# Three-layer compressed interaction network over gathered embeddings, with a top MLP

A Trainium2 kernel in raw Bass, and a series of changes to it. Each change is traced through the code, then its result is given.

Pool gathers embedding rows for 32 groups of 512 columns (8 batches of 4 groups), and the sync queue (for group 1 of the first batch the Scalar engine's queue) writes them to DRAM and reloads them as `x0_cols`; the sync queue also moves the shifted factors. The Vector engine forms pair products, which the Tensor engine multiplies by the folded first-layer weights into `X1_BANK`. For the second layer each 128-column tile passes through ten banks in a ring of five. The Scalar engine scales four of these banks and the Vector engine accumulates the other six into `terms`, which Pool's tree and the Vector engine's `reduce` turn into `x2`; the Tensor engine then sums `x2` against `x0_diag` for layer three. All engines run separate programs in one block, ordered only by counted semaphores, some of which start with credits; a three-layer MLP over the pooled results ends the kernel.

## The inputs

The reference program's inputs, by name, type and shape:

~~~text
dense_ctx: float32 [1024, 16]
ids: int32 [1024, 39]
tbl_0: float32 [12500, 16]
tbl_1: float32 [1250, 16]
tbl_2: float32 [1000, 16]
tbl_3: float32 [12500, 16]
tbl_4: float32 [12500, 16]
tbl_5: float32 [12500, 16]
tbl_6: float32 [125000, 16]
tbl_7: float32 [125000, 16]
tbl_8: float32 [125000, 16]
tbl_9: float32 [125000, 16]
tbl_10: float32 [1250, 16]
tbl_11: float32 [125000, 16]
tbl_12: float32 [1000, 16]
tbl_13: float32 [1000, 16]
tbl_14: float32 [125000, 16]
tbl_15: float32 [1000, 16]
tbl_16: float32 [1250, 16]
tbl_17: float32 [125000, 16]
tbl_18: float32 [12500, 16]
tbl_19: float32 [12500, 16]
tbl_20: float32 [1000, 16]
tbl_21: float32 [1000, 16]
tbl_22: float32 [125000, 16]
tbl_23: float32 [1250, 16]
tbl_24: float32 [1000, 16]
tbl_25: float32 [1250, 16]
tbl_26: float32 [1250, 16]
tbl_27: float32 [125000, 16]
tbl_28: float32 [12500, 16]
tbl_29: float32 [1250, 16]
tbl_30: float32 [125000, 16]
tbl_31: float32 [1000, 16]
tbl_32: float32 [12500, 16]
tbl_33: float32 [1000, 16]
tbl_34: float32 [1000, 16]
tbl_35: float32 [12500, 16]
tbl_36: float32 [125000, 16]
tbl_37: float32 [1250, 16]
tbl_38: float32 [1250, 16]
W_top1: float32 [400, 512]
b_top1: float32 [512]
W_top2: float32 [512, 256]
b_top2: float32 [256]
W_top3: float32 [256, 1]
L0_rec_f0: float32 [1521, 128]
L0_rec_f1: float32 [4992, 128]
L0_rec_f2: float32 [4992, 128]
~~~

## The kernel

This version passes the check below.

~~~python
from contextlib import ExitStack
import numpy as np
import concourse.bass as bass
from concourse import mybir
F32 = mybir.dt.float32
F32R = mybir.dt.float32r
U32 = mybir.dt.uint32
ALU = mybir.AluOpType
ACT = mybir.ActivationFunctionType
AX_X = mybir.AxisListType.X
P = 128
B, F, D, G = 1024, 39, 16, 128
H1, H2 = 512, 256
DENSE = 16
TB = P // D
TILES = 4
GCOLS = TILES * P
BATCH = P
GROUPS = BATCH * D // GCOLS
STEPS = GROUPS * TILES
NBATCH = B // BATCH
NGROUP = GROUPS * NBATCH
SHIFTS = F // 2 + 1
SPT = P // F
KT = -(-SHIFTS // SPT)
KR = SPT * F
FX = F + 1
CYCLIC = KR + KT - 1
FB = 4
BANKS = -(-F // FB)
RING = 5
ACT_BANKS = (0, 3, 5, 7)
NA = len(ACT_BANKS)
DVE_BANKS = tuple(q for q in range(BANKS) if q not in ACT_BANKS)
MACS = sum(min(FB, F - FB * q) for q in DVE_BANKS)
CHAINS = 2
TERMS = NA * FB
W1_CHUNKS = 3
S3_BANK, X1_BANK, MISC_BANK = 5, 6, 7
SPLIT = (0, 1, 2)
NS = len(SPLIT)
CIN1_ORDER = (0, 1, 3, 4, 5, 6, 2)
FIRST_AT, FIRST_BANK = (0, 0), 4
PRODUCTS = ((0, 1), (0, 3), (0, 5), (0, 7), (0, 9), (1, 1), (1, 3))
SCALARS = (1, 0)
S3_AT = 5
HIGHS = ((0, 2), (0, 4), (0, 7))
POOL_LOWS = {0: (0, 1), 1: (2,)}
CIN1 = ((1, 8), (2, 1), (2, 4), (2, 6), (2, 8), (3, 1), (3, 4))
STORE_X1, SPLIT_X1 = (3, 4), (3, 5)
CIN3 = (7, 8, 9)
L1_BANKS = ((6, 0, 1, 2), (3, 4, 0, 1))
L2_BANKS = ((6, 2), (3, 4))
L3_BANKS = (5, 2)
SAMPLES = P // GROUPS
FOUR = P // SAMPLES
FETCHES = -(-F // FOUR)
AHEAD = 3
TREE = (8, 4)
LEFT = TREE[-1]
REDUCE_AT = 9
def layout_constants():
    mask = (np.arange(P)[:, None] // D == np.arange(TB)[None, :]).astype(np.float32)
    return mask, np.eye(P, dtype=np.float32)
def grouped_ids(ids, sizes):
    padded = np.zeros((B, FETCHES * FOUR), ids.dtype)
    padded[:, :F] = ids
    base = np.zeros(FETCHES * FOUR, np.uint32)
    base[1:F] = np.cumsum(sizes)[:F - 1]
    grouped = padded.reshape(NBATCH, GROUPS, SAMPLES, FETCHES, FOUR).transpose(0, 4, 2, 1, 3)
    base = np.broadcast_to(base.reshape(FETCHES, FOUR).T[:, None, None, :], (FOUR, SAMPLES, GROUPS, FETCHES))
    return grouped.reshape(NBATCH, P, GROUPS * FETCHES), base.reshape(P, GROUPS * FETCHES)
def pair_rows():
    k, i, f = np.ogrid[:KT, :SPT, :F]
    g, h = (f - KT * i) % F, (f + k) % F
    apart = KT * i + k + 0 * f
    return g * F + h, h * F + g, apart
def cin_tower(nc, dense_ctx, ids, first_row, tables, w_top1, b_top1, w_top2, b_top2, w_top3,
              w0_pair, w0_mirror, f1, f2, c_mask, c_eye, rows, out):
    with ExitStack() as ctx:
        def sb(name, shape, dt=F32):
            return ctx.enter_context(nc.sbuf_tensor(name, shape, dt))
        def sem(name):
            return ctx.enter_context(nc.semaphore(name))
        w1_high = sb("w1_high", [P, F * G], F32R)
        w1_low = sb("w1_low", [P, F * G], F32R)
        w2 = sb("w2", [P, F, G])
        w0 = sb("w0", [KR, KT, G])
        w0_high = sb("w0_high", [KR, NS, G], F32R)
        w0_low = sb("w0_low", [KR, NS, G], F32R)
        mask = sb("mask", [P, TB])
        eye = sb("eye", [P, P])
        ids_now = sb("ids_now", [P, GROUPS * FETCHES], U32)
        x0_in = sb("x0_in", [P, 2, FETCHES, D])
        ids_base = sb("ids_base", [P, GROUPS * FETCHES], U32)
        row_at = sb("row_at", [P, GROUPS * FETCHES], U32)
        x0_cols = sb("x0_cols", [CYCLIC, BATCH * D])
        x0_first = sb("x0_first", [KR, 2, GCOLS])
        prods = sb("prods", [P, KT, GCOLS])
        prods_high = sb("prods_high", [KR, NS, GCOLS], F32R)
        prods_low = sb("prods_low", [KR, NS, GCOLS], F32R)
        x1_high = sb("x1_high", [P, 2, GCOLS], F32R)
        x1_low = sb("x1_low", [P, 2, GCOLS], F32R)
        x0_scal = sb("x0_scal", [P, 2, TILES, F])
        x0_diag = sb("x0_diag", [P, 2, TILES, TB, FX])
        terms = sb("terms", [P, 2, TERMS, G])
        x2 = sb("x2", [P, 2, G])
        s3 = sb("s3", [P, FX, BATCH])
        r1 = sb("r1", [P, B])
        r2 = sb("r2", [P, B])
        r3 = sb("r3", [P, B])
        wt1 = sb("wt1", [P, 3, H1])
        wt1_dense = sb("wt1_dense", [DENSE, H1])
        wt2 = sb("wt2", [P, H1 // P, H2])
        wt3 = sb("wt3", [P, H2 // P])
        bt1 = sb("bt1", [P, H1 // P])
        bt2 = sb("bt2", [P, H2 // P])
        dense_rows = sb("dense_rows", [P, NBATCH, DENSE])
        dense_t = sb("dense_t", [DENSE, B])
        w1_raw = s3[:, :, :].rearrange("p f b -> p (f b)")[:, 0:F * G]
        terms_flat = terms[:, :, :, :].rearrange("p a t g -> p (a t g)")
        w0_a, w0_b = (terms_flat[0:KR, i * KT * G:(i + 1) * KT * G] for i in range(2))
        h1 = terms_flat[:, 0:2 * H1 // P * 512].rearrange("p (h c n) -> p h c n", h=2, c=H1 // P)
        h2 = prods[:, 0:2 * H2 // P, :].rearrange("p (h c) n -> p h c n", h=2)
        y_row = x0_cols[0:1, 0:B]
        ps = ctx.enter_context(nc.psum_tensor("ps", [P, 8, 512], F32))
        s_ids = sem("ids_loaded")
        s_const = sem("constants_loaded")
        s_w1 = [sem(f"w1_loaded{c}") for c in range(W1_CHUNKS)]
        s_w0 = sem("w0_loaded")
        s_w2 = sem("w2_loaded")
        s_top = sem("mlp_weights_loaded")
        s_dense = sem("dense_loaded")
        s_gather = [sem(f"rows_gathered{i}") for i in range(2)]
        s_ones = sem("x0_diag_cleared")
        s_zero = sem("x0_diag_zeroed")
        s_fps = sem("first_factor_in_psum")
        s_w1h = sem("w1_high_ready")
        s_w1l = sem("w1_low_ready")
        s_w0s = sem("w0_folded")
        s_w0h = sem("w0_high_ready")
        s_w0l = sem("w0_low_ready")
        s_row = sem("rows_numbered")
        s_load = sem("x0_cols_loaded")
        s_put = sem("rows_put_by_table")
        s_first = [sem(f"first_factor_moved{i}") for i in range(2)]
        s_second = [sem(f"second_factor_moved{k}") for k in range(1, KT)]
        s_prod = sem("products_ready")
        s_high = sem("product_highs_ready")
        s_plow = sem("product_lows_by_pool")
        s_x1 = sem("x1_summed")
        s_x1h = sem("x1_high_ready")
        s_x1l = sem("x1_low_ready")
        s_r1 = sem("r1_ready")
        s_st = sem("scalars_turned")
        s_scal = sem("scalars_stored")
        s_y = sem("y_bank_ready")
        s_ya = sem("y_bank_scaled")
        s_mac = sem("macs_done")
        s_tree = sem("partial_adds")
        s_x2 = sem("x2_ready")
        s_diag = [sem(f"x0_diag_moved{i}") for i in range(2)]
        s_s3 = sem("s3_summed")
        s_s3e = sem("s3_stored")
        s_l3 = sem("r3_summed")
        s_r = sem("r2_r3_stored")
        s_den = sem("dense_turned")
        s_dene = sem("dense_stored")
        s_h1 = sem("h1_summed")
        s_h1e = sem("h1_stored")
        s_h2 = sem("h2_summed")
        s_h2e = sem("h2_stored")
        s_out = sem("y_summed")
        s_oute = sem("y_stored")
        s_done = sem("output_written")
        CREDIT_A, CREDIT_MAC, CREDIT_X2, CREDIT_S3, CREDIT_S3E, CREDIT_R = NA, MACS, 2, 2, 1, 1
        POOL_PARTS = [i for parts in POOL_LOWS.values() for i in parts]
        def low_ready(gf, i):
            return s_plow, (gf - 1) * len(POOL_PARTS) + POOL_PARTS.index(i) + 1
        def split_low(eng, gf, i):
            eng.wait_ge(s_high, (gf - 1) * NS + i + 1)
            eng.tensor_tensor(prods_low[:, i, :], prods[0:KR, SPLIT[i], :],
                              prods_high[:, i, :].bitcast(F32), ALU.subtract).then_inc(low_ready(gf, i)[0], 1)
        def banks_before(kind, n):
            t, q = divmod(n, BANKS)
            return t * len(kind) + sum(1 for k in kind if k < q)
        def macs_before(n):
            t, q = divmod(n, BANKS)
            return t * MACS + sum(min(FB, F - FB * k) for k in DVE_BANKS if k < q)
        def put(queue, bt, j):
            queue.wait_ge(s_gather[j % 2], (bt * (GROUPS // 2) + j // 2 + 1) * (16 * FETCHES))
            queue.dma_start(rows[j % GROUPS].rearrange("(n p) d -> p n d", p=P), x0_in[:, j % 2, :, :]).then_inc(s_put, 16)
        def load_cols(queue, gf, j):
            g = j % GROUPS
            queue.wait_ge(s_put, gf * 16 + 16)
            source = rows[g].rearrange("(f b) d -> f (b d)", b=SAMPLES)
            for i in range(SPT + 1):
                n = min(F, CYCLIC - i * F)
                queue.dma_start(x0_cols[i * F:i * F + n, g * GCOLS:(g + 1) * GCOLS], source[0:n, :]).then_inc(s_load, 16)
        def prologue_then_batches(eng, step, prologue, tail):
            prologue()
            for u in range(2):
                step(0, u, False)
            with eng.Fori(0, NBATCH - 1) as bt:
                for u in range(2, STEPS + 2):
                    step(bt, u, False)
            for u in range(2, STEPS):
                step(NBATCH - 1, u, True)
            tail(NBATCH - 1)
        block = ctx.enter_context(nc.Block())
        @block.sync
        def _(sp):
            sp.dma_start(ids_now[:, :], ids[0].bitcast(U32)).then_inc(s_ids, 16)
            sp.dma_start(ids_base[:, :], first_row[:, :]).then_inc(s_ids, 16)
            sp.dma_start(w0_a.rearrange("r (k m) -> r k m", m=G), w0_pair.rearrange("k r m -> r k m")) \
                .then_inc(s_w0, 16)
            sp.dma_start(w0_b.rearrange("r (k m) -> r k m", m=G), w0_mirror.rearrange("k r m -> r k m")) \
                .then_inc(s_w0, 16)
            f1_v = f1.rearrange("(f g) m -> g f m", g=G)
            n = F // W1_CHUNKS
            for c in range(W1_CHUNKS):
                sp.dma_start(w1_raw[:, c * n * G:(c + 1) * n * G].rearrange("p (f m) -> p f m", m=G),
                             f1_v[:, c * n:(c + 1) * n, :]).then_inc(s_w1[c], 16)
            def load_ids(bt):
                sp.wait_ge(s_row, bt)
                sp.dma_start(ids_now[:, :], ids[bt].bitcast(U32)).then_inc(s_ids, 16)
            def load_late():
                sp.dma_start(w2[:, :, :], f2.rearrange("(f g) m -> g f m", g=G)).then_inc(s_w2, 16)
                sp.dma_start(wt1[:, :, :], w_top1[0:3 * P, :].rearrange("(k p) n -> p k n", p=P)).then_inc(s_top, 16)
                sp.dma_start(wt1_dense[:, :], w_top1[3 * P:3 * P + DENSE, :]).then_inc(s_top, 16)
                sp.dma_start(wt2[:, :, :], w_top2.rearrange("(k p) n -> p k n", p=P)).then_inc(s_top, 16)
                sp.dma_start(wt3[:, :], w_top3[:, :]).then_inc(s_top, 16)
                sp.dma_start(bt1[:, :], b_top1[:, :]).then_inc(s_top, 16)
                sp.dma_start(bt2[:, :], b_top2[:, :]).then_inc(s_top, 16)
            def move_first(j):
                at = j % GROUPS * GCOLS
                for i in range(SPT):
                    row = -KT * i % F
                    sp.dma_start(x0_first[i * F:(i + 1) * F, j % 2, :], x0_cols[row:row + F, at:at + GCOLS]) \
                        .then_inc(s_first[j % 2], 16)
            def move_diag(gf, j):
                sp.wait_ge(s_scal, gf + 1)
                sp.wait_ge(s_s3, gf * TILES - TILES + CREDIT_S3)
                for b in range(TB):
                    rows = slice(b * D, (b + 1) * D)
                    sp.dma_start(x0_diag[rows, j % 2, :, b, 0:F], x0_scal[rows, j % 2, :, :]) \
                        .then_inc(s_diag[j % 2], 16)
            def move(gf, j):
                if j > 0:
                    sp.wait_ge(s_x1, gf)
                at = j % GROUPS * GCOLS
                for k in range(1, KT):
                    sp.dma_start(prods[0:KR, k, :], x0_cols[k:k + KR, at:at + GCOLS]).then_inc(s_second[k - 1], 16)
            def next_cols(gf, j):
                sp.wait_ge(s_load, gf * (16 * (SPT + 1)) + 16 * (SPT + 1))
                move_first(j)
            def feed(bt, j, more=True):
                gf = bt * GROUPS + j
                move(gf, j)
                if more:
                    put(sp, bt, j + 1)
                move_diag(gf, j)
                if more:
                    load_cols(sp, gf + 1, j + 1)
                    next_cols(gf + 1, j + 1)
            load_ids(1)
            put(sp, 0, 0)
            load_cols(sp, 0, 0)
            next_cols(0, 0)
            move(0, 0)
            next_cols(1, 1)
            move(1, 1)
            sp.wait_ge(s_ones, 1)
            sp.wait_ge(s_scal, 1)
            for b in range(TB):
                rows_b = slice(b * D, (b + 1) * D)
                sp.dma_start(x0_diag[rows_b, 0, :, b, 0:F], x0_scal[rows_b, 0, :, :]).then_inc(s_diag[0], 16)
            load_late()
            put(sp, 0, 2)
            move_diag(1, 1)
            load_cols(sp, 2, 2)
            next_cols(2, 2)
            for j in range(2, GROUPS + 1):
                feed(0, j)
            with sp.Fori(1, NBATCH - 1) as bt:
                load_ids(bt + 1)
                for j in range(1, GROUPS + 1):
                    feed(bt, j)
            for j in range(1, GROUPS):
                feed(NBATCH - 1, j, j < GROUPS - 1)
            for h in range(2):
                sp.wait_ge(s_oute, h + 1)
                sp.dma_start(out.rearrange("b o -> o b")[:, h * 512:(h + 1) * 512],
                             y_row[:, h * 512:(h + 1) * 512]).then_inc(s_done, 16)
            sp.wait_ge(s_done, 32)
        @block.gpsimd
        def _(pool):
            pool.sem_inc(s_x2, CREDIT_X2)
            def number_rows():
                pool.tensor_tensor(row_at[:, :], ids_now[:, :], ids_base[:, :], ALU.add).then_inc(s_row, 1)
            def gather(j, n):
                at = j % GROUPS * FETCHES + n
                pool.indirect_dma_start(
                    out=x0_in[:, j % 2, n, :], out_offset=None, in_=tables,
                    in_offset=bass.IndirectOffsetOnAxis(ap=row_at[:, at:at + 1], axis=0),
                ).then_inc(s_gather[j % 2], 16)
            def prologue():
                pool.wait_ge(s_ids, 32)
                number_rows()
                pool.wait_ge(s_row, 1)
                for j in range(AHEAD):
                    if j >= 2:
                        pool.wait_ge(s_put, 16 * (j - 1))
                    for n in range(FETCHES):
                        gather(j, n)
            def add_up(bt, u, front=True):
                gf = bt * GROUPS + u // TILES + 1
                if front:
                    for i in POOL_LOWS.get(u % TILES, ()):
                        split_low(pool, gf, i)
                t = terms[:, u % 2]
                pool.wait_ge(s_ya, bt * (STEPS * NA) + NA * (u + 1) + CREDIT_A)
                pool.wait_ge(s_mac, bt * (STEPS * MACS) + MACS * (u + 1) + CREDIT_MAC)
                for i, n in enumerate(TREE):
                    if i:
                        pool.wait_ge(s_tree, bt * (STEPS * len(TREE)) + len(TREE) * u + i)
                    nc.gpsimd.tensor_tensor(t[:, 0:n], t[:, 0:n], t[:, n:2 * n], ALU.add).then_inc(s_tree, 1)
            def gathers(u):
                t = u % TILES
                return range(FETCHES * t // TILES, FETCHES * (t + 1) // TILES)
            prologue()
            with pool.Fori(0, NBATCH - 1) as bt:
                for u in range(STEPS):
                    if u == TILES:
                        pool.wait_ge(s_ids, bt * 16 + 3 * 16)
                        pool.wait_ge(s_gather[1], (bt * (GROUPS // 2) + GROUPS // 2) * (16 * FETCHES))
                        number_rows()
                        pool.wait_ge(s_row, bt + 2)
                    if u % TILES == 0:
                        pool.wait_ge(s_put, (bt * GROUPS + u // TILES + AHEAD - 1) * 16)
                    add_up(bt, u)
                    for n in gathers(u):
                        gather(u // TILES + AHEAD, n)
            for u in range(STEPS):
                if u == 0:
                    pool.wait_ge(s_put, (NBATCH * GROUPS - 2) * 16)
                add_up(NBATCH - 1, u, u < STEPS - TILES)
                if u < TILES:
                    for n in gathers(u):
                        gather(u // TILES + AHEAD, n)
        @block.tensor
        def _(pe):
            pe.sem_inc(s_s3, CREDIT_S3)
            def turn_scalars(gf, j):
                pe.wait_ge(s_const, 16 * 2)
                pe.wait_ge(s_scal, gf)
                for t in range(TILES):
                    at = (j % GROUPS * TILES + t) * P
                    mm = nc.tensor.transpose(ps[:, MISC_BANK, t * F:(t + 1) * F],
                                             x0_cols[0:F, at:at + P], eye[0:F, 0:F])
                mm.then_inc(s_st, 1)
            def cin1(gf, k, first=False):
                order = range(KT) if first else CIN1_ORDER
                if k == order[0] and not first:
                    pe.wait_ge(s_prod, (gf + 1) * KT)
                if k in SPLIT and not first:
                    i = SPLIT.index(k)
                    pe.wait_ge(*low_ready(gf, i))
                    passes = ((w0_high[:, i, :], prods_high[:, i, :]), (w0_low[:, i, :], prods_high[:, i, :]),
                              (w0_high[:, i, :], prods_low[:, i, :]))
                else:
                    if first:
                        pe.wait_ge(s_prod, k + 1)
                    passes = ((w0[:, k, :], prods[0:KR, k, :]),)
                for n, (w, x) in enumerate(passes):
                    mm = nc.tensor.matmul(ps[:, X1_BANK, :], w, x, start=(k == order[0] and n == 0),
                                          stop=(k == order[-1] and n == len(passes) - 1))
                if k == order[-1]:
                    mm.then_inc(s_x1, 1)
            def cin2(bt, u, q, scalars_next):
                n = BANKS * u + q
                old = n - RING
                if old % BANKS in ACT_BANKS:
                    pe.wait_ge(s_ya, bt * (STEPS * NA) + banks_before(ACT_BANKS, old + 1) + CREDIT_A)
                else:
                    pe.wait_ge(s_mac, bt * (STEPS * MACS) + macs_before(old + 1) + CREDIT_MAC)
                if u % TILES == 0 and q == 0:
                    pe.wait_ge(s_x1h, bt * GROUPS + u // TILES + 1)
                    pe.wait_ge(s_x1l, bt * GROUPS + u // TILES + 1)
                par, at = u // TILES % 2, u % TILES * P
                width = min(FB, F - FB * q) * G
                y = ps[:, n % RING, 0:width]
                high = w1_high[:, q * FB * G:q * FB * G + width]
                low = w1_low[:, q * FB * G:q * FB * G + width]
                nc.tensor.matmul(y, x1_high[:, par, at:at + P], high, start=True, stop=False)
                nc.tensor.matmul(y, x1_high[:, par, at:at + P], low, start=False, stop=False)
                if scalars_next:
                    pe.wait_ge(s_load, (bt * GROUPS + u // TILES + 2) * (16 * (SPT + 1)))
                nc.tensor.matmul(y, x1_low[:, par, at:at + P], high, start=False, stop=True) \
                    .then_inc(s_y, 1)
            def sum_s3(bt, u):
                pe.wait_ge(s_x2, bt * STEPS + u - 1 + CREDIT_X2)
                j, t = divmod(u - 2, TILES)
                if t == 0:
                    pe.wait_ge(s_diag[j % 2], (bt * (GROUPS // 2) + j // 2 + 1) * (16 * TB))
                pe.wait_ge(s_s3e, bt * STEPS + u - 2 + CREDIT_S3E)
                nc.tensor.matmul(ps[:, S3_BANK, 0:TB * FX], x2[:, u % 2, :],
                                 x0_diag[:, j % 2, t].rearrange("p b f -> p (b f)"),
                                 start=True, stop=True).then_inc(s_s3, 1)
            def cin3(bt, lo, hi, scalars=NGROUP):
                if lo == 0:
                    pe.wait_ge(s_s3e, bt * STEPS + STEPS + CREDIT_S3E)
                    pe.wait_ge(s_scal, scalars)
                for f in range(lo, hi):
                    mm = nc.tensor.matmul(ps[:, MISC_BANK, 0:BATCH], w2[:, f, :], s3[:, f, :],
                                          start=(f == 0), stop=(f == F - 1))
                if hi == F:
                    mm.then_inc(s_l3, 1)
            def prologue():
                pe.wait_ge(s_const, 16 * 2)
                pe.wait_ge(s_dense, 16)
                for c in range(NBATCH // 4):
                    for i in range(4):
                        mm = nc.tensor.transpose(ps[0:DENSE, c, i * P:(i + 1) * P],
                                                 dense_rows[:, 4 * c + i, :], eye[:, :])
                    mm.then_inc(s_den, 1)
                pe.wait_ge(s_dene, NBATCH // 4)
                pe.wait_ge(s_load, 16 * (SPT + 1))
                turn_scalars(0, 0)
                pe.wait_ge(s_w0s, 1)
                for k in range(KT):
                    cin1(0, k, True)
                pe.wait_ge(s_w0h, NS)
                pe.wait_ge(s_w0l, NS)
                pe.wait_ge(s_w1h, W1_CHUNKS)
                pe.wait_ge(s_w1l, W1_CHUNKS)
            def step(bt, u, last):
                tile, j = u % TILES, u // TILES + 1
                front = not (last and j == GROUPS)
                gf = bt * GROUPS + j
                for q in range(BANKS):
                    scalars = front and (tile, q) == SCALARS
                    if (tile, q) == SCALARS and j == 2:
                        pe.wait_ge(s_r, bt * 2 + CREDIT_R)
                    cin2(bt, u, q, scalars)
                    if q == S3_AT and u >= 2:
                        sum_s3(bt, u)
                    if scalars:
                        turn_scalars(gf, j)
                    if front and (tile, q) in CIN1:
                        n = CIN1.index((tile, q))
                        cin1(gf, CIN1_ORDER[n])
                    if u == 1 and q == BANKS - 1:
                        pe.wait_ge(s_w2, 16)
                    if u == STEPS + 1 and q in CIN3:
                        part = CIN3.index(q)
                        cin3(bt, F * part // len(CIN3), F * (part + 1) // len(CIN3), gf + 1)
            def layer1(h):
                cols = slice(h * 512, (h + 1) * 512)
                terms1 = [(wt1_dense, dense_t)] + [(wt1[:, k, :], x) for k, x in enumerate((r1, r2, r3))]
                for c, bank in enumerate(L1_BANKS[h]):
                    if h == 0 and bank < RING:
                        pe.wait_ge(s_ya, NBATCH * STEPS * NA + CREDIT_A)
                        pe.wait_ge(s_mac, NBATCH * STEPS * MACS + CREDIT_MAC)
                    for k, (w, x) in enumerate(terms1):
                        mm = nc.tensor.matmul(ps[:, bank, :], w[:, c * P:(c + 1) * P], x[:, cols],
                                              start=(k == 0), stop=(k == len(terms1) - 1))
                    mm.then_inc(s_h1, 1)
            def layer2(h):
                for c, bank in enumerate(L2_BANKS[h]):
                    for k in range(H1 // P):
                        if c == 0:
                            pe.wait_ge(s_h1e, 4 * h + k + 1)
                        mm = nc.tensor.matmul(ps[:, bank, :], wt2[:, k, c * P:(c + 1) * P],
                                              h1[:, h, k, :], start=(k == 0), stop=(k == H1 // P - 1))
                    mm.then_inc(s_h2, 1)
            def layer3(h):
                for k in range(H2 // P):
                    pe.wait_ge(s_h2e, 2 * h + k + 1)
                    mm = nc.tensor.matmul(ps[0:1, L3_BANKS[h], :], wt3[:, k:k + 1], h2[:, h, k, :],
                                          start=(k == 0), stop=(k == H2 // P - 1))
                mm.then_inc(s_out, 1)
            def tail(bt):
                sum_s3(bt, STEPS)
                pe.wait_ge(s_r1, NGROUP)
                pe.wait_ge(s_top, 16 * 6)
                layer1(0)
                sum_s3(bt, STEPS + 1)
                layer2(0)
                cin3(bt, 0, F)
                layer3(0)
                pe.wait_ge(s_r, 2 * NBATCH + CREDIT_R)
                layer1(1)
                layer2(1)
                layer3(1)
            prologue_then_batches(pe, step, prologue, tail)
        @block.scalar
        def _(act):
            act.dma_start(eye[:, :], c_eye[:, :]).then_inc(s_const, 16)
            act.dma_start(mask[:, :], c_mask[:, :]).then_inc(s_const, 16)
            act.dma_start(dense_rows[:, :, :], dense_ctx.rearrange("(c p) k -> p c k", p=P)) \
                .then_inc(s_dense, 16)
            act.sem_inc(s_ya, CREDIT_A)
            act.sem_inc(s_s3e, CREDIT_S3E)
            act.sem_inc(s_r, CREDIT_R)
            def store_scalars(gf, j, guard):
                act.wait_ge(s_st, gf + 1)
                if guard:
                    act.wait_ge(s_mac, gf * (TILES * MACS) - TILES * MACS + CREDIT_MAC)
                    if j > 1:
                        act.wait_ge(s_s3, gf * TILES - 2 * TILES + 1 + CREDIT_S3)
                nc.scalar.activation(x0_scal[:, j % 2, :, :],
                                     ps[:, MISC_BANK, 0:TILES * F].rearrange("p (t f) -> p t f", f=F),
                                     ACT.Copy).then_inc(s_scal, 1)
            def store_first(bt, j, bank):
                act.wait_ge(s_first[j % 2], (bt * (GROUPS // 2) + j // 2 + 1) * (16 * SPT))
                if j > 0:
                    act.wait_ge(s_r1, bt * GROUPS + j)
                nc.scalar.activation(ps[0:KR, bank, :], x0_first[:, j % 2, :], ACT.Copy).then_inc(s_fps, 1)
            def split_high(gf, i):
                act.wait_ge(s_prod, gf * KT + SPLIT[i] + 1)
                nc.scalar.activation(prods_high[:, i, :], prods[0:KR, SPLIT[i], :], ACT.Copy).then_inc(s_high, 1)
            def store_x1(gf, j):
                act.wait_ge(s_x1, gf + 1)
                nc.scalar.activation(x1_high[:, j % 2, :], ps[:, X1_BANK, :], ACT.Copy).then_inc(s_x1h, 1)
            def scale(bt, u, q):
                if q == ACT_BANKS[0]:
                    act.wait_ge(s_x2, bt * STEPS + u - 1 + CREDIT_X2)
                    if u % TILES == 0:
                        act.wait_ge(s_scal, bt * GROUPS + u // TILES + 1)
                act.wait_ge(s_y, bt * (STEPS * BANKS) + BANKS * u + q + 1)
                for i in range(FB):
                    f = FB * q + i
                    op = nc.scalar.activation(
                        terms[:, u % 2, FB * ACT_BANKS.index(q) + i, :],
                        ps[:, (BANKS * u + q) % RING, i * G:(i + 1) * G], ACT.Copy,
                        scale=x0_scal[:, u // TILES % 2, u % TILES, f:f + 1])
                op.then_inc(s_ya, 1)
            def store_s3(bt, u):
                if u == 2:
                    act.wait_ge(s_r, bt * 2 + CREDIT_R)
                act.wait_ge(s_s3, bt * STEPS + u - 1 + CREDIT_S3)
                at = (u - 2) * TB
                nc.scalar.activation(s3[:, :, at:at + TB],
                                     ps[:, S3_BANK, 0:TB * FX].rearrange("p (b f) -> p f b", f=FX),
                                     ACT.Copy).then_inc(s_s3e, 1)
            def store_r(bt):
                act.wait_ge(s_s3e, bt * STEPS + STEPS + CREDIT_S3E)
                nc.scalar.activation(r2[:, bass.ds(bt * BATCH, BATCH)], s3[:, F, :], ACT.Copy).then_inc(s_r, 1)
                act.wait_ge(s_l3, bt + 1)
                nc.scalar.activation(r3[:, bass.ds(bt * BATCH, BATCH)], ps[:, MISC_BANK, 0:BATCH],
                                     ACT.Copy).then_inc(s_r, 1)
            def prologue():
                act.wait_ge(s_w0s, 1)
                for i, k in enumerate(SPLIT):
                    nc.scalar.activation(w0_high[:, i, :], w0[:, k, :], ACT.Copy).then_inc(s_w0h, 1)
                n = F // W1_CHUNKS * G
                for c in range(W1_CHUNKS):
                    act.wait_ge(s_w1[c], 16)
                    nc.scalar.activation(w1_high[:, c * n:(c + 1) * n], w1_raw[:, c * n:(c + 1) * n],
                                         ACT.Copy).then_inc(s_w1h, 1)
                for c in range(NBATCH // 4):
                    act.wait_ge(s_den, c + 1)
                    nc.scalar.activation(dense_t[:, c * 512:(c + 1) * 512], ps[0:DENSE, c, :],
                                         ACT.Copy).then_inc(s_dene, 1)
                store_scalars(0, 0, False)
                store_first(0, 0, FIRST_BANK)
                act.wait_ge(s_put, 16)
                act.wait_ge(s_load, 16 * (SPT + 1))
                put(act, 0, 1)
                load_cols(act, 1, 1)
                store_x1(0, 0)
            def step(bt, u, last):
                tile, j = u % TILES, u // TILES + 1
                front = not (last and j == GROUPS)
                gf = bt * GROUPS + j
                for q in range(BANKS):
                    if q in ACT_BANKS:
                        scale(bt, u, q)
                    if front and (tile, q) == FIRST_AT:
                        store_first(bt, j, X1_BANK)
                    if q == S3_AT + 1 and u >= 2:
                        store_s3(bt, u)
                    if front and (tile, q) == SCALARS:
                        store_scalars(gf, j, True)
                    if front and (tile, q) in HIGHS:
                        split_high(gf, HIGHS.index((tile, q)))
                    if front and (tile, q) == STORE_X1:
                        store_x1(gf, j)
                if u == STEPS + 1:
                    store_r(bt)
            def store_h1(h):
                for c, bank in enumerate(L1_BANKS[h]):
                    act.wait_ge(s_h1, 4 * h + c + 1)
                    nc.scalar.activation(h1[:, h, c, :], ps[:, bank, :], ACT.Relu,
                                         bias=bt1[:, c:c + 1]).then_inc(s_h1e, 1)
            def store_h2(h):
                for c, bank in enumerate(L2_BANKS[h]):
                    act.wait_ge(s_h2, 2 * h + c + 1)
                    nc.scalar.activation(h2[:, h, c, :], ps[:, bank, :], ACT.Relu,
                                         bias=bt2[:, c:c + 1]).then_inc(s_h2e, 1)
            def store_y(h):
                act.wait_ge(s_out, h + 1)
                nc.scalar.activation(y_row[:, h * 512:(h + 1) * 512], ps[0:1, L3_BANKS[h], :],
                                     ACT.Copy).then_inc(s_oute, 1)
            def tail(bt):
                store_s3(bt, STEPS)
                store_h1(0)
                store_s3(bt, STEPS + 1)
                store_h2(0)
                store_r(bt)
                store_y(0)
                store_h1(1)
                store_h2(1)
                store_y(1)
            prologue_then_batches(act, step, prologue, tail)
        @block.vector
        def _(dve):
            dve.sem_inc(s_mac, CREDIT_MAC)
            def multiply(bt, j, k, bank):
                if k == 0:
                    dve.wait_ge(s_fps, bt * GROUPS + j + 1)
                else:
                    dve.wait_ge(s_second[k - 1], (bt * GROUPS + j + 1) * 16)
                at = j % GROUPS * GCOLS
                second = prods[0:KR, k, :] if k else x0_cols[0:KR, at:at + GCOLS]
                nc.vector.tensor_tensor(prods[0:KR, k, :], second, ps[0:KR, bank, :], ALU.mult) \
                    .then_inc(s_prod, 1)
            def split_x1(gf, j):
                dve.wait_ge(s_x1h, gf + 1)
                nc.vector.tensor_tensor(x1_low[:, j % 2, :], ps[:, X1_BANK, :],
                                        x1_high[:, j % 2, :].bitcast(F32), ALU.subtract).then_inc(s_x1l, 1)
                nc.vector.tensor_reduce(r1[:, bass.ds(gf * (GCOLS // D), GCOLS // D)],
                                        ps[:, X1_BANK, :].rearrange("p (b d) -> p b d", d=D),
                                        AX_X, ALU.add).then_inc(s_r1, 1)
            def reduce(bt, u):
                dve.wait_ge(s_tree, bt * (STEPS * len(TREE)) + len(TREE) * (u + 1))
                dve.wait_ge(s_s3, bt * STEPS + u - 1 + CREDIT_S3)
                nc.vector.tensor_reduce(x2[:, u % 2], terms[:, u % 2, 0:LEFT, :].rearrange("p t g -> p g t"),
                                        AX_X, ALU.add).then_inc(s_x2, 1)
            def mac(bt, u, q):
                if q == DVE_BANKS[0]:
                    dve.wait_ge(s_ya, bt * (STEPS * NA) + NA * u + 1 + CREDIT_A)
                    if u % TILES == 0:
                        dve.wait_ge(s_scal, bt * GROUPS + u // TILES + 1)
                dve.wait_ge(s_y, bt * (STEPS * BANKS) + BANKS * u + q + 1)
                done = macs_before(q)
                for i in range(min(FB, F - FB * q)):
                    f, n = FB * q + i, done + i
                    acc = terms[:, u % 2, n % CHAINS, :]
                    y = ps[:, (BANKS * u + q) % RING, i * G:(i + 1) * G]
                    x0 = x0_scal[:, u // TILES % 2, u % TILES, f:f + 1]
                    if n >= CHAINS:
                        dve.wait_ge(s_mac, bt * (STEPS * MACS) + MACS * u + n - CHAINS + 1 + CREDIT_MAC)
                    nc.vector.scalar_tensor_tensor(out=acc, in0=y, scalar=x0, in1=acc, op0=ALU.mult,
                                                   op1=ALU.add).then_inc(s_mac, 1)
            def prologue():
                diag = x0_diag[:, :, :, :, :].rearrange("p a t b f -> p (a t) b f")
                nc.vector.memset(diag[:, :, :, :], 0.0).then_inc(s_zero, 1)
                dve.wait_ge(s_zero, 1)
                dve.wait_ge(s_const, 16 * 2)
                nc.vector.tensor_copy(diag[:, :, :, F], mask[:, :].unsqueeze(1).to_broadcast([P, 2 * TILES, TB])) \
                    .then_inc(s_ones, 1)
                dve.wait_ge(s_w0, 32)
                nc.vector.tensor_tensor(w0[:, :, :].rearrange("r k m -> r (k m)"), w0_a, w0_b, ALU.add) \
                    .then_inc(s_w0s, 1)
                dve.wait_ge(s_w0h, NS)
                for i, k in enumerate(SPLIT):
                    nc.vector.tensor_tensor(w0_low[:, i, :], w0[:, k, :], w0_high[:, i, :].bitcast(F32),
                                            ALU.subtract).then_inc(s_w0l, 1)
                n = F // W1_CHUNKS * G
                for c in range(W1_CHUNKS):
                    dve.wait_ge(s_w1h, c + 1)
                    nc.vector.tensor_tensor(w1_low[:, c * n:(c + 1) * n], w1_raw[:, c * n:(c + 1) * n],
                                            w1_high[:, c * n:(c + 1) * n].bitcast(F32), ALU.subtract) \
                        .then_inc(s_w1l, 1)
                for k in range(KT):
                    multiply(0, 0, k, FIRST_BANK)
                split_x1(0, 0)
            def step(bt, u, last):
                tile, j = u % TILES, u // TILES + 1
                front = not (last and j == GROUPS)
                gf = bt * GROUPS + j
                for q in range(BANKS):
                    if q in DVE_BANKS:
                        mac(bt, u, q)
                    if q == REDUCE_AT and u > 0:
                        reduce(bt, u - 1)
                    if front and (tile, q) in PRODUCTS:
                        multiply(bt, j, PRODUCTS.index((tile, q)), X1_BANK)
                    if front and (tile, q) == SPLIT_X1:
                        split_x1(gf, j)
            prologue_then_batches(dve, step, prologue, lambda bt: reduce(bt, STEPS - 1))
TOP = ("W_top1", "b_top1", "W_top2", "b_top2", "W_top3")
def kernel(**inputs):
    import concourse.bacc as bacc
    from concourse.bass_utils import run_bass_kernel_spmd
    rows, mirror, apart = pair_rows()
    f0 = np.asarray(inputs["L0_rec_f0"])
    w0_pair = np.zeros((KT, SPT, F, G), f0.dtype)
    w0_mirror = np.zeros((KT, SPT, F, G), f0.dtype)
    there, mirrored = apart < SHIFTS, (apart < SHIFTS) & (apart > 0)
    w0_pair[there] = f0[rows[there]]
    w0_mirror[mirrored] = f0[mirror[mirrored]]
    c_mask, c_eye = layout_constants()
    tables = [np.asarray(inputs[f"tbl_{f}"]) for f in range(F)]
    ids, first_row = grouped_ids(np.asarray(inputs["ids"]), [len(t) for t in tables])
    named = {"dense_ctx": inputs["dense_ctx"], "ids": ids, "first_row": first_row,
             "tables": np.concatenate(tables, axis=0)}
    named |= {name: inputs[name] for name in TOP}
    for name in ("b_top1", "b_top2", "W_top3"):
        named[name] = np.asarray(inputs[name]).reshape(-1, P).T
    named |= {"w0_pair": w0_pair.reshape(KT, KR, G), "w0_mirror": w0_mirror.reshape(KT, KR, G),
              "f1": inputs["L0_rec_f1"], "f2": inputs["L0_rec_f2"],
              "c_mask": c_mask, "c_eye": c_eye}
    nc = bacc.Bacc("TRN2", target_bir_lowering=False, num_devices=1)
    arrays, ap = {}, {}
    for name, x in named.items():
        a = np.ascontiguousarray(x)
        arrays["in_" + name] = a
        ap[name] = nc.dram_tensor("in_" + name, a.shape, mybir.dt.from_np(a.dtype), kind="ExternalInput").ap()
    out = nc.dram_tensor("out_y", (B, 1), F32, kind="ExternalOutput").ap()
    rows = nc.dram_tensor("x0_rows", (GROUPS, FETCHES * P, D), F32, kind="Internal").ap()
    cin_tower(nc, ap["dense_ctx"], ap["ids"], ap["first_row"], ap["tables"],
              *[ap[name] for name in TOP], ap["w0_pair"], ap["w0_mirror"], ap["f1"], ap["f2"],
              ap["c_mask"], ap["c_eye"], rows, out)
    r = run_bass_kernel_spmd(nc, [arrays], core_ids=[0])
    return r.results[0]["out_y"]
~~~

## The check

Each version is built for the chip and then run in the instruction-level simulator with its race detector on. The run must end, and the outputs must be finite and agree with the reference within bounds. A version can fail by a data race (a PSUM bank conflict among them), a semaphore race, a deadlock, NaN or inf, wrong values, a read of memory that it has not written, or a refusal by the build. The simulator fills memory that was never written with NaN and refuses most reads of bytes that still belong to an earlier tile.

## Change 1, to the kernel above

~~~diff
--- before.py
+++ after.py
@@ -56,9 +56,7 @@
 FOUR = P // SAMPLES
 FETCHES = -(-F // FOUR)
 AHEAD = 3
-TREE = (8, 4)
-LEFT = TREE[-1]
-REDUCE_AT = 9
+TREE = (8, 4, 2)
 def layout_constants():
     mask = (np.arange(P)[:, None] // D == np.arange(TB)[None, :]).astype(np.float32)
     return mask, np.eye(P, dtype=np.float32)
@@ -325,6 +323,9 @@
                     if i:
                         pool.wait_ge(s_tree, bt * (STEPS * len(TREE)) + len(TREE) * u + i)
                     nc.gpsimd.tensor_tensor(t[:, 0:n], t[:, 0:n], t[:, n:2 * n], ALU.add).then_inc(s_tree, 1)
+                pool.wait_ge(s_tree, bt * (STEPS * len(TREE)) + len(TREE) * (u + 1))
+                pool.wait_ge(s_s3, bt * STEPS + u - 1 + CREDIT_S3)
+                nc.gpsimd.tensor_tensor(x2[:, u % 2], t[:, 0], t[:, 1], ALU.add).then_inc(s_x2, 1)
             def gathers(u):
                 t = u % TILES
                 return range(FETCHES * t // TILES, FETCHES * (t + 1) // TILES)
@@ -633,11 +634,6 @@
                 nc.vector.tensor_reduce(r1[:, bass.ds(gf * (GCOLS // D), GCOLS // D)],
                                         ps[:, X1_BANK, :].rearrange("p (b d) -> p b d", d=D),
                                         AX_X, ALU.add).then_inc(s_r1, 1)
-            def reduce(bt, u):
-                dve.wait_ge(s_tree, bt * (STEPS * len(TREE)) + len(TREE) * (u + 1))
-                dve.wait_ge(s_s3, bt * STEPS + u - 1 + CREDIT_S3)
-                nc.vector.tensor_reduce(x2[:, u % 2], terms[:, u % 2, 0:LEFT, :].rearrange("p t g -> p g t"),
-                                        AX_X, ALU.add).then_inc(s_x2, 1)
             def mac(bt, u, q):
                 if q == DVE_BANKS[0]:
                     dve.wait_ge(s_ya, bt * (STEPS * NA) + NA * u + 1 + CREDIT_A)
@@ -684,13 +680,11 @@
                 for q in range(BANKS):
                     if q in DVE_BANKS:
                         mac(bt, u, q)
-                    if q == REDUCE_AT and u > 0:
-                        reduce(bt, u - 1)
                     if front and (tile, q) in PRODUCTS:
                         multiply(bt, j, PRODUCTS.index((tile, q)), X1_BANK)
                     if front and (tile, q) == SPLIT_X1:
                         split_x1(gf, j)
-            prologue_then_batches(dve, step, prologue, lambda bt: reduce(bt, STEPS - 1))
+            prologue_then_batches(dve, step, prologue, lambda bt: None)
 TOP = ("W_top1", "b_top1", "W_top2", "b_top2", "W_top3")
 def kernel(**inputs):
     import concourse.bacc as bacc
~~~

The final reduction of `terms` into `x2` moves from `reduce` on the Vector engine to `add_up` on the Pool engine, where `TREE` gains a level and one more addition writes `x2`. Two things are to be checked: whether Pool's new wait on `s_s3` is always met without needing work queued behind it, and whether `s_tree` and `s_x2` counts match every wait on them.

`sum_s3(bt, u)` makes increment number 16·bt + u − 1 of `s_s3` beyond `CREDIT_S3` = 2, and it reads `x2[:, u % 2]` of tile u − 2. Pool's new wait asks for 16·bt + u + 1, which is exactly that sum. On the Tensor engine it stands at bank 5 of step u, ahead of `cin2` for banks 6 to 9. Just before, Pool waits for all 23 macs of tile u, among them bank 9's, and the Trainium skill's page "TensorE: Matmul & The Clock Gate" says matmuls complete in program order. The `s_s3` count is therefore there when Pool asks. Tiles 0 and 1 of batch 0 need only 1 and 2, which the credit covers.

`TREE` has three entries, so `s_tree` rises by 3 per tile. The waits are 48·bt + 3u + 1, 48·bt + 3u + 2 and, after the loop, 48·bt + 3(u + 1), one before each addition but the first. Sixteen terms become 8, 4 and 2, and `t[:, 0]` plus `t[:, 1]` is the full sum. `s_x2` rises once per tile to 2 + 128 = 130, the last count that `sum_s3(7, 17)` requires, and `scale` reuses a half of `terms` only after that half's addition.

Verdict: it passes the check.

Result: the version passed the check.

## Change 2, on top of change 1

~~~diff
--- before.py
+++ after.py
@@ -56,7 +56,9 @@
 FOUR = P // SAMPLES
 FETCHES = -(-F // FOUR)
 AHEAD = 3
-TREE = (8, 4, 2)
+TREE = (8, 4)
+LEFT = TREE[-1]
+REDUCE_AT = 9
 def layout_constants():
     mask = (np.arange(P)[:, None] // D == np.arange(TB)[None, :]).astype(np.float32)
     return mask, np.eye(P, dtype=np.float32)
~~~

`TREE` goes back to two levels and the constants `LEFT` and `REDUCE_AT` return, while `add_up` keeps its last addition of `t[:, 0]` and `t[:, 1]` into `x2`. Two things are to be checked: whether `t[:, 0]` and `t[:, 1]` together hold all `TERMS` partial sums when `x2` is written, and whether the `s_tree` waits match `len(TREE)` increments per tile.

`TERMS` is 16. With `TREE = (8, 4)` Pool adds slots 8 to 15 onto 0 to 7, then slots 4 to 7 onto 0 to 3. Four partial sums remain: slot s has been folded into slot s mod 4. The next line adds only `t[:, 0]` and `t[:, 1]` into `x2[:, u % 2]`, and no line reads the sums left in `t[:, 2]` and `t[:, 3]`; `LEFT` and `REDUCE_AT` return without any user.

The Scalar engine stores bank 0, 3, 5 and 7 into slots 0–3, 4–7, 8–11 and 12–15, feature 4q + i at position i. The two ignored slots thus hold features 2, 14, 22, 30 and 3, 15, 23, 31. The Vector engine's macs go to slots 0 and 1 alone, so these eight of 39 features are missing from every `x2`.

`s_tree` rises by 2 per tile, and the waits are 32·bt + 2u + 1 and 32·bt + 2(u + 1), so the counts agree and every engine runs on. The short `x2` goes through `sum_s3` into `s3`, then into `r2`, `r3` and the MLP, and the output is wrong.

Verdict: it gives wrong values.

Result: the version gave wrong values.

~~~text
output 0 (1024, 1): relative error 5.541e-01 (under 2e-2 is asked for); farthest at (715, 0): 1.6680643558502197 for -7.583794116973877
~~~

## Change 3, to the kernel above

~~~diff
--- before.py
+++ after.py
@@ -690,7 +690,7 @@
                         multiply(bt, j, PRODUCTS.index((tile, q)), X1_BANK)
                     if front and (tile, q) == SPLIT_X1:
                         split_x1(gf, j)
-            prologue_then_batches(dve, step, prologue, lambda bt: reduce(bt, STEPS - 1))
+            prologue_then_batches(dve, step, prologue, lambda bt: None)
 TOP = ("W_top1", "b_top1", "W_top2", "b_top2", "W_top3")
 def kernel(**inputs):
     import concourse.bacc as bacc
~~~

The Vector engine's tail no longer calls `reduce(bt, STEPS - 1)`; the calls to `reduce` inside `step` stay. Two things are to be checked: whether `s_x2` still reaches the count that `sum_s3(bt, STEPS + 1)` waits for in the Tensor engine's tail, and whether `x2` holds the last tile's sum before `h1` overwrites its half of `terms`.

Inside `step`, `reduce(bt, u - 1)` is called for every u above 0. The Vector engine runs u = 1 once, u = 2 to 17 in seven loop trips, and u = 2 to 15 for the last batch: 1 + 112 + 14 = 127 calls. With `CREDIT_X2` = 2, `s_x2` ends at 129. The tail call was the one for tile 15 of batch 7. `sum_s3(bt, STEPS + 1)` waits for 7·16 + 17 − 1 + 2 = 130, and no instruction on any queue is left to add one.

The Tensor engine stops there, after `layer1(0)` and before `layer2(0)`. `s_s3` stays at 2 + 127 = 129, so the Scalar engine, after `store_h1(0)`, stops in `store_s3(bt, STEPS + 1)`, which needs 130. `store_y(0)` lies behind it, so the sync queue never gets `s_oute` at 1.

As to `x2`: tile 15's sum is never written, and `x2[:, 1]` keeps tile 13's. `terms[:, 1]` is the half that `h1[:, 1]` would cover, but `store_h1(1)` is behind the stopped wait. What fails is the count; the program deadlocks.

Verdict: it deadlocks.

Result: the version deadlocked.

~~~text
DeadlockException: Deadlock detected!
simulate(): machine quiescent with 17 timeline(s) still parked — deadlock:
  core 0 I-3234: parked on SemWait { wait: SyncWait { sync_type: semaphore, id: 143, ant_name: Some("x2_ready"), wait_mode: sem_ge_imm, wait_value: Some(130), wait_reg: None }, receive_overhead_ns: 12 }
  core 0 I-4493: parked on SemWait { wait: SyncWait { sync_type: semaphore, id: 146, ant_name: Some("s3_summed"), wait_mode: sem_ge_imm, wait_value: Some(130), wait_reg: None }, receive_overhead_ns: 8 }
  core 0 I-4495: parked on DeviceAcquire { device: Engine { engine: Activation, component: WAIT_STAGE }, role: OTHER, parts: DeviceParts { mask: 65535, mode: 0 } }
  core 0 I-4497: parked on DeviceAcquire { device: Engine { engine: Activation, component: WAIT_STAGE }, role: OTHER, parts: DeviceParts { mask: 65535, mode: 0 } }
[cut]
~~~

## Change 4, to the kernel above

~~~diff
--- before.py
+++ after.py
@@ -684,8 +684,6 @@
                 for q in range(BANKS):
                     if q in DVE_BANKS:
                         mac(bt, u, q)
-                    if q == REDUCE_AT and u > 0:
-                        reduce(bt, u - 1)
                     if front and (tile, q) in PRODUCTS:
                         multiply(bt, j, PRODUCTS.index((tile, q)), X1_BANK)
                     if front and (tile, q) == SPLIT_X1:
~~~

The call to `reduce(bt, u - 1)` is removed from the Vector engine's `step`, and the call in its tail stays. Two things are to be checked: whether `s_x2` rises once per tile beyond `CREDIT_X2`, as the waits in `scale` and `sum_s3` require, and whether the tail's `reduce` finds its `s_tree` and `s_s3` counts reached.

`s_x2` has two sources: `pool.sem_inc(s_x2, CREDIT_X2)` gives 2, and each `reduce` gives 1. Without the call in `step`, the only `reduce` left is in the Vector engine's tail, after all eight batches. Steps 0 and 1 get by, since `scale` asks there for 1 and 2. At step 2, bank 0, `scale` waits for 2 − 1 + 2 = 3, and the Scalar engine stops with `s_x2` at 2.

By then `s_ya` holds its credit of 4 plus four per step, 12. The Vector engine reaches `mac(0, 2, 1)`, whose first wait is `NA * u + 1 + CREDIT_A` = 13. That increment is the Scalar engine's bank 0 of step 2, behind the wait on `s_x2`. The increment of `s_x2` is in the Vector engine's tail, behind this `mac`. The circle is closed.

The tail's `reduce` would need `s_tree` at 256 and `s_s3` at 128. Pool stops at tile 2, which needs `s_ya` at 16, so neither count is reached. That call alone would also raise `s_x2` only to 3 of the 130 required. The program deadlocks in step 2.

Verdict: it deadlocks.

Result: the version deadlocked.

~~~text
DeadlockException: Deadlock detected!
simulate(): machine quiescent with 11 timeline(s) still parked — deadlock:
  Core 0: DVE waits for ACT, ACT waits for DVE.
  The program has branches, so an instruction said to be still to come may never run.
  Core 0: DVE is stuck at I-7351 (FusedRegOps, just before kernel.py:655): y_bank_scaled (Sem140) is 12 and must be >= 13. ACT I-3436 (Activation, kernel.py:534) would add 1, but comes 4 instructions after I-7332, where ACT is stuck; 119 more instructions would add to it.
  Core 0: ACT is stuck at I-7332 (FusedRegOps, just before kernel.py:534): x2_ready (Sem143) is 2 and must be >= 3. DVE I-7270 (TensorReduce, kernel.py:639) would add 1, but comes 1297 instructions after I-7351, where DVE is stuck.
[cut]
~~~

## Change 5, on top of change 1

~~~diff
--- before.py
+++ after.py
@@ -340,6 +340,8 @@
                     if u % TILES == 0:
                         pool.wait_ge(s_put, (bt * GROUPS + u // TILES + AHEAD - 1) * 16)
                     add_up(bt, u)
+                    if u == TILES:
+                        pool.wait_ge(s_row, bt + 2)
                     for n in gathers(u):
                         gather(u // TILES + AHEAD, n)
             for u in range(STEPS):
@@ -566,10 +568,6 @@
                                          ACT.Copy).then_inc(s_dene, 1)
                 store_scalars(0, 0, False)
                 store_first(0, 0, FIRST_BANK)
-                act.wait_ge(s_put, 16)
-                act.wait_ge(s_load, 16 * (SPT + 1))
-                put(act, 0, 1)
-                load_cols(act, 1, 1)
                 store_x1(0, 0)
             def step(bt, u, last):
                 tile, j = u % TILES, u // TILES + 1
~~~

The Scalar engine's prologue loses its waits on `s_put` and `s_load` and its calls to `put` and `load_cols` for group 1, and Pool gains a wait on `s_row` after `add_up`. Two things are to be checked: whether group 1 is still put and loaded before `next_cols(1, 1)` waits on `s_load`, and whether `row_at` is complete before the following `gather` calls.

Before `next_cols(1, 1)` the sync queue issues `put(sp, 0, 0)` and `load_cols(sp, 0, 0)`: one transfer on `s_put`, 16, and `SPT + 1` = 4 on `s_load`, 64. Group 1's pair was issued by the Scalar engine's prologue, and those lines are gone. `next_cols(1, 1)` waits for `s_load` at 64 + 64 = 128. The next `load_cols` on any queue is group 2's, further down the same sync queue, so the sync queue stops at 64 for good.

`move_first(1)` sits behind that wait, so `s_first[1]` stays 0. In step 0 the Scalar engine's `store_first(0, 1, X1_BANK)` needs 48 and stops. `s_fps` stays 1, so the Vector engine, after the four macs of bank 1, stops at `multiply` for group 1, which needs 2. `s_mac` is then 23 + 4 = 27, and the Tensor engine's bank 7 needs bank 2's macs, 31. Pool wants `s_put` at 32 and has 16.

As to `row_at`: the wait on `s_row` directly after `number_rows()` is still there, so the added one repeats a count already reached. The deadlock comes from the missing load.

Verdict: it deadlocks.

Result: the version deadlocked.

~~~text
DeadlockException: Deadlock detected!
simulate(): machine quiescent with 30 timeline(s) still parked — deadlock:
  core 0 I-1445: parked on DeviceAcquire { device: Engine { engine: PE, component: WAIT_STAGE }, role: OTHER, parts: DeviceParts { mask: 65535, mode: 0 } }
  core 0 I-1445: parked on SemWait { wait: SyncWait { sync_type: semaphore, id: 141, ant_name: Some("macs_done"), wait_mode: sem_ge_imm, wait_value: Some(31), wait_reg: None }, receive_overhead_ns: 29 }
  core 0 I-1446: parked on DeviceAcquire { device: Engine { engine: PE, component: WAIT_STAGE }, role: OTHER, parts: DeviceParts { mask: 65535, mode: 0 } }
  core 0 I-1447: parked on DeviceAcquire { device: Engine { engine: PE, component: WAIT_STAGE }, role: OTHER, parts: DeviceParts { mask: 65535, mode: 0 } }
[cut]
~~~

## Change 6, on top of change 1

~~~diff
--- before.py
+++ after.py
@@ -185,16 +185,6 @@
         def macs_before(n):
             t, q = divmod(n, BANKS)
             return t * MACS + sum(min(FB, F - FB * k) for k in DVE_BANKS if k < q)
-        def put(queue, bt, j):
-            queue.wait_ge(s_gather[j % 2], (bt * (GROUPS // 2) + j // 2 + 1) * (16 * FETCHES))
-            queue.dma_start(rows[j % GROUPS].rearrange("(n p) d -> p n d", p=P), x0_in[:, j % 2, :, :]).then_inc(s_put, 16)
-        def load_cols(queue, gf, j):
-            g = j % GROUPS
-            queue.wait_ge(s_put, gf * 16 + 16)
-            source = rows[g].rearrange("(f b) d -> f (b d)", b=SAMPLES)
-            for i in range(SPT + 1):
-                n = min(F, CYCLIC - i * F)
-                queue.dma_start(x0_cols[i * F:i * F + n, g * GCOLS:(g + 1) * GCOLS], source[0:n, :]).then_inc(s_load, 16)
         def prologue_then_batches(eng, step, prologue, tail):
             prologue()
             for u in range(2):
@@ -230,6 +220,16 @@
                 sp.dma_start(wt3[:, :], w_top3[:, :]).then_inc(s_top, 16)
                 sp.dma_start(bt1[:, :], b_top1[:, :]).then_inc(s_top, 16)
                 sp.dma_start(bt2[:, :], b_top2[:, :]).then_inc(s_top, 16)
+            def put(bt, j):
+                sp.wait_ge(s_gather[j % 2], (bt * (GROUPS // 2) + j // 2 + 1) * (16 * FETCHES))
+                sp.dma_start(rows[j % GROUPS].rearrange("(n p) d -> p n d", p=P), x0_in[:, j % 2, :, :]).then_inc(s_put, 16)
+            def load_cols(gf, j):
+                g = j % GROUPS
+                sp.wait_ge(s_put, gf * 16 + 16)
+                source = rows[g].rearrange("(f b) d -> f (b d)", b=SAMPLES)
+                for i in range(SPT + 1):
+                    n = min(F, CYCLIC - i * F)
+                    sp.dma_start(x0_cols[i * F:i * F + n, g * GCOLS:(g + 1) * GCOLS], source[0:n, :]).then_inc(s_load, 16)
             def move_first(j):
                 at = j % GROUPS * GCOLS
                 for i in range(SPT):
@@ -256,27 +256,29 @@
                 gf = bt * GROUPS + j
                 move(gf, j)
                 if more:
-                    put(sp, bt, j + 1)
+                    put(bt, j + 1)
                 move_diag(gf, j)
                 if more:
-                    load_cols(sp, gf + 1, j + 1)
+                    load_cols(gf + 1, j + 1)
                     next_cols(gf + 1, j + 1)
             load_ids(1)
-            put(sp, 0, 0)
-            load_cols(sp, 0, 0)
+            put(0, 0)
+            load_cols(0, 0)
             next_cols(0, 0)
             move(0, 0)
-            next_cols(1, 1)
-            move(1, 1)
             sp.wait_ge(s_ones, 1)
             sp.wait_ge(s_scal, 1)
             for b in range(TB):
                 rows_b = slice(b * D, (b + 1) * D)
                 sp.dma_start(x0_diag[rows_b, 0, :, b, 0:F], x0_scal[rows_b, 0, :, :]).then_inc(s_diag[0], 16)
+            put(0, 1)
+            load_cols(1, 1)
+            next_cols(1, 1)
+            move(1, 1)
             load_late()
-            put(sp, 0, 2)
+            put(0, 2)
             move_diag(1, 1)
-            load_cols(sp, 2, 2)
+            load_cols(2, 2)
             next_cols(2, 2)
             for j in range(2, GROUPS + 1):
                 feed(0, j)
@@ -566,10 +568,6 @@
                                          ACT.Copy).then_inc(s_dene, 1)
                 store_scalars(0, 0, False)
                 store_first(0, 0, FIRST_BANK)
-                act.wait_ge(s_put, 16)
-                act.wait_ge(s_load, 16 * (SPT + 1))
-                put(act, 0, 1)
-                load_cols(act, 1, 1)
                 store_x1(0, 0)
             def step(bt, u, last):
                 tile, j = u % TILES, u // TILES + 1
~~~

The put and column load of group 1 move from the Scalar engine's queue to the sync queue, after the first `x0_diag` copies, and `put` and `load_cols` become local to that block. Two things are to be checked: whether `s_ones` and `s_scal` reach their counts without group 1's columns, and whether `s_put` and `s_load` thresholds still identify each group's transfers.

`s_ones` comes from the Vector engine's prologue, after its own `s_zero` and the constants. `s_scal` reaches 1 in `store_scalars(0, 0, False)`, which needs `turn_scalars(0, 0)`; that stands behind a wait for `s_load` at 64, group 0's four loads. The Scalar engine's earlier waits are on `s_w0s`, `s_w1` and `s_den`, all fed by initial loads. Nothing there uses group 1, so the sync queue passes both waits. `put(0, 1)` then needs `s_gather[1]` at 160, and Pool's prologue issued those ten gathers. Pool's loop waits for `s_put` at 32 until then, and no step up to this point needs that loop.

Each `put` adds 16 to `s_put` and each `load_cols` 64 to `s_load`. The sync queue now issues all of them. Group 0's load waited for 16 before `put(0, 1)` is issued, and `load_cols(1, 1)` waits for 32 before `put(0, 2)`. `next_cols(0, 0)` waited for 64 before group 1's loads are issued, and `next_cols(1, 1)` for 128 before group 2's. One group is in flight per semaphore, so each threshold names one group. `move(1, 1)` still waits for `s_x1` at 1 before overwriting `prods`.

Verdict: it passes the check.

Result: the version passed the check.

## Change 7, on top of change 6

~~~diff
--- before.py
+++ after.py
@@ -129,7 +129,7 @@
         s_w2 = sem("w2_loaded")
         s_top = sem("mlp_weights_loaded")
         s_dense = sem("dense_loaded")
-        s_gather = [sem(f"rows_gathered{i}") for i in range(2)]
+        s_gather = sem("rows_gathered")
         s_ones = sem("x0_diag_cleared")
         s_zero = sem("x0_diag_zeroed")
         s_fps = sem("first_factor_in_psum")
@@ -220,8 +220,8 @@
                 sp.dma_start(wt3[:, :], w_top3[:, :]).then_inc(s_top, 16)
                 sp.dma_start(bt1[:, :], b_top1[:, :]).then_inc(s_top, 16)
                 sp.dma_start(bt2[:, :], b_top2[:, :]).then_inc(s_top, 16)
-            def put(bt, j):
-                sp.wait_ge(s_gather[j % 2], (bt * (GROUPS // 2) + j // 2 + 1) * (16 * FETCHES))
+            def put(gf, j):
+                sp.wait_ge(s_gather, gf * (16 * FETCHES) + 16 * FETCHES)
                 sp.dma_start(rows[j % GROUPS].rearrange("(n p) d -> p n d", p=P), x0_in[:, j % 2, :, :]).then_inc(s_put, 16)
             def load_cols(gf, j):
                 g = j % GROUPS
@@ -252,11 +252,10 @@
             def next_cols(gf, j):
                 sp.wait_ge(s_load, gf * (16 * (SPT + 1)) + 16 * (SPT + 1))
                 move_first(j)
-            def feed(bt, j, more=True):
-                gf = bt * GROUPS + j
+            def feed(gf, j, more=True):
                 move(gf, j)
                 if more:
-                    put(bt, j + 1)
+                    put(gf + 1, j + 1)
                 move_diag(gf, j)
                 if more:
                     load_cols(gf + 1, j + 1)
@@ -271,23 +270,23 @@
             for b in range(TB):
                 rows_b = slice(b * D, (b + 1) * D)
                 sp.dma_start(x0_diag[rows_b, 0, :, b, 0:F], x0_scal[rows_b, 0, :, :]).then_inc(s_diag[0], 16)
-            put(0, 1)
+            put(1, 1)
             load_cols(1, 1)
             next_cols(1, 1)
             move(1, 1)
             load_late()
-            put(0, 2)
+            put(2, 2)
             move_diag(1, 1)
             load_cols(2, 2)
             next_cols(2, 2)
             for j in range(2, GROUPS + 1):
-                feed(0, j)
+                feed(j, j)
             with sp.Fori(1, NBATCH - 1) as bt:
                 load_ids(bt + 1)
                 for j in range(1, GROUPS + 1):
-                    feed(bt, j)
+                    feed(bt * GROUPS + j, j)
             for j in range(1, GROUPS):
-                feed(NBATCH - 1, j, j < GROUPS - 1)
+                feed((NBATCH - 1) * GROUPS + j, j, j < GROUPS - 1)
             for h in range(2):
                 sp.wait_ge(s_oute, h + 1)
                 sp.dma_start(out.rearrange("b o -> o b")[:, h * 512:(h + 1) * 512],
@@ -303,7 +302,7 @@
                 pool.indirect_dma_start(
                     out=x0_in[:, j % 2, n, :], out_offset=None, in_=tables,
                     in_offset=bass.IndirectOffsetOnAxis(ap=row_at[:, at:at + 1], axis=0),
-                ).then_inc(s_gather[j % 2], 16)
+                ).then_inc(s_gather, 16)
             def prologue():
                 pool.wait_ge(s_ids, 32)
                 number_rows()
@@ -336,12 +335,13 @@
                 for u in range(STEPS):
                     if u == TILES:
                         pool.wait_ge(s_ids, bt * 16 + 3 * 16)
-                        pool.wait_ge(s_gather[1], (bt * (GROUPS // 2) + GROUPS // 2) * (16 * FETCHES))
+                        pool.wait_ge(s_gather, bt * (16 * FETCHES * GROUPS) + 16 * FETCHES * GROUPS)
                         number_rows()
-                        pool.wait_ge(s_row, bt + 2)
                     if u % TILES == 0:
                         pool.wait_ge(s_put, (bt * GROUPS + u // TILES + AHEAD - 1) * 16)
                     add_up(bt, u)
+                    if u == TILES:
+                        pool.wait_ge(s_row, bt + 2)
                     for n in gathers(u):
                         gather(u // TILES + AHEAD, n)
             for u in range(STEPS):
~~~

The two `s_gather` semaphores become one, counted by global group, and Pool's wait on `s_row` moves from after `number_rows` to after `add_up`. Two things are to be checked: whether `s_gather` at the threshold in `put` proves that every gather of that group has landed in `x0_in`, and whether `row_at` is rewritten only after its last reader and complete before its next.

Pool's prologue issues `gather(j, n)` for groups 0 and 1 back to back: the first `s_put` wait stands before group 2. Twenty gathers of 16 increments each are then in flight, and all now count on the single `s_gather`, 320 in total. `put(0, 0)` waits for 0 + 16·10 = 160 and then copies `x0_in[:, 0]` to `rows`.

The Trainium skill's page "DMA: Bandwidth & Descriptors" says that a transfer's engines finish independently, and that with two transfers in flight on one semaphore the later one's early completions can fill the count. So the 160 can include increments of group 1's gathers, which fill `x0_in[:, 1]`, while part of `x0_in[:, 0]` has not landed. No other line orders group 0's gathers before this `put`. The wait does not identify its producers, which is a semaphore race and a hazard on the chip too.

`row_at` itself is in order. At u = 4 exactly 40 gathers per batch have been issued, so the threshold 640·bt + 640 covers every reader before `number_rows()`. The `s_row` wait after `add_up`, which does not touch `row_at`, still precedes the next `gather`.

Verdict: it fails with a semaphore race.

Result: the version failed with a semaphore race.

~~~text
SemaphoreRace: SP (I-62) waits for semaphore $109 rows_gathered >= 160, which can be met by Pool (I-507) (incremented it to 16), Pool (I-510) (incremented it to 32), Pool (I-513) (incremented it to 48), Pool (I-516) (incremented it to 64), Pool (I-519) (incremented it to 80), Pool (I-522) (incremented it to 96), Pool (I-525) (incremented it to 112), Pool (I-528) (incremented it to 128), Pool (I-531) (incremented it to 144), Pool (I-534) (incremented it to 160) and also by Pool (I-537) (incremented it to 176), Pool (I-540) (incremented it to 192), Pool (I-543) (incremented it to 208), Pool (I-546) (incremented it to 224), Pool (I-549) (incremented it to 240), Pool (I-552) (incremented it to 256), Pool (I-555) (incremented it to 272), Pool (I-558) (incremented it to 288), Pool (I-561) (incremented it to 304), Pool (I-564) (incremented it to 320): on hardware the wait may pass after either.
~~~
